# A change to a kernel

A Trainium2 kernel in Tile for eight cores. Each change is traced through the code before it is run; then its result is given, and at the end why.

## The kernel

This version passes the check below.

~~~python
import math
import ml_dtypes
import numpy as np
import concourse.bass as bass
from concourse import mybir
BF = mybir.dt.bfloat16
F32 = mybir.dt.float32
I32 = mybir.dt.int32
ALU = mybir.AluOpType
ACTF = mybir.ActivationFunctionType
AX = mybir.AxisListType
ALL8 = ("core_a", "core_b", "hbm")
GROUPS = [list(range(8))]
def input_shard_spec():
    return {
        "L0_ffn_w_gate": (ALL8, None),
        "L0_ffn_w_up": (ALL8, None),
        "L0_ffn_w_down": (None, ALL8),
        "L1_attn_q_b_w": (ALL8, None),
        "L1_attn_kv_b_w": (ALL8, None),
        "L1_attn_o_w": (None, ALL8),
        "L1_ffn_w_gate_up": (ALL8, None),
        "L1_ffn_w_proj": (None, ALL8),
    }
def _bf(a):
    return np.ascontiguousarray(a, dtype=np.float32).astype(ml_dtypes.bfloat16)
def _rope(dim):
    inv = 1.0 / 10000.0 ** (np.arange(0, dim, 2, dtype=np.float32) / dim)
    fr = np.outer(np.arange(1024, dtype=np.float32), inv)
    emb = np.concatenate([fr, fr], -1)
    return np.cos(emb), np.sin(emb)
def _rot_lhsT(dim):
    m = np.zeros((128, 128), np.float32)
    for p in range(128):
        d, base = p % dim, p - p % dim
        if d < dim // 2:
            m[base + d + dim // 2, p] = -1.0
        else:
            m[base + d - dim // 2, p] = 1.0
    return m
def _own_tokens(c):
    return np.array([128 * k + 16 * c + r for k in range(8) for r in range(16)])
def _tables():
    p = np.arange(128)
    c0, s0 = _rope(32)
    t0 = np.zeros((8, 128, 2, 128), np.float32)
    for c in range(8):
        tok = 128 * c + np.arange(128)
        t0[c, :, 0, :] = c0[tok][:, p % 32].T
        t0[c, :, 1, :] = s0[tok][:, p % 32].T
    c1, s1 = _rope(64)
    t1 = np.zeros((8, 128, 2 * 256 + 2 * 64 + 16), np.float32)
    for c in range(8):
        tok = _own_tokens(c)
        ct, st = c1[tok][:, p % 64].T, s1[tok][:, p % 64].T
        t1[c, :, 0:128], t1[c, :, 128:256] = ct, ct
        t1[c, :, 256:384], t1[c, :, 384:512] = st, st
        t1[c, :, 512:576] = c1[tok]
        sn = s1[tok].copy()
        sn[:, :32] *= -1.0
        t1[c, :, 576:640] = sn
        t1[c, :, 640:656] = -30000.0 * (p[:, None] > (16 * c + np.arange(16))[None, :])
    tri = -30000.0 * (p[:, None] > p[None, :])
    const = np.concatenate([np.eye(128), _rot_lhsT(32), _rot_lhsT(64), tri], axis=1)
    return _bf(t0), _bf(t1), _bf(const)
def kernel(tc, ins, outs):
    from contextlib import ExitStack
    nc = tc.nc
    with ExitStack() as es:
        E = mybir.EngineType
        es.enter_context(tc.manual_schedule(engines={E.PE, E.Activation, E.DVE, E.Pool, E.SP}))
        _body(tc, nc, ins, outs[0], es)
def _body(tc, nc, ins, out, es):
    from contextlib import ExitStack
    x_in = ins["L0_attn_hidden_states"]
    t0_np, t1_np, const_np = _tables()
    t0_d = nc.inline_tensor(t0_np, name="rope0")
    t1_d = nc.inline_tensor(t1_np, name="rope1")
    const_d = nc.inline_tensor(const_np, name="consts")
    V, A, P, T = nc.vector, nc.scalar, nc.gpsimd, nc.tensor
    top = es.enter_context(tc.sbuf_pool(name="top", bufs=1))
    st = es.enter_context(tc.sbuf_pool(name="st", bufs=2))
    pp = es.enter_context(tc.psum_pool(name="pp", bufs=2))
    def tl(shape, dt, name, pool=None):
        return (pool or top).tile(shape, dt, name=name)
    def psA(shape, dt=F32):
        return pp.tile(shape, dt, name="psA", tag="A")
    def psB(shape, dt=F32):
        return pp.tile(shape, dt, name="psB", tag="B")
    def psF(shape, dt=F32):
        return pp.tile(shape, dt, name="psF", tag="F")
    ffp = [tl([128, 8, 512], BF, "ff%d" % i) for i in range(6)]
    qabs = [tl([128, 8, 512], BF, "qabs%d" % h) for h in range(2)]
    qpe = tl([128, 8, 384], BF, "qpe")
    ckv_b = [tl([128, 8, 2, 128], BF, "ckv%d" % b) for b in range(2)]
    xres = [tl([128, 512], F32, "xres%d" % b) for b in range(2)]
    const = tl([128, 512], BF, "const")
    ident, rot32, rot64, tri = (const[:, i * 128:(i + 1) * 128] for i in range(4))
    t1 = tl([128, 656], BF, "t1")
    ones = tl([128, 128], BF, "ones")
    aT = tl([128, 4, 576], BF, "aT")
    q_send = [tl([128, 384], BF, "q_send%d" % h) for h in range(2)]
    qpe_send = tl([128, 384], BF, "qpe_send")
    wov_send = [tl([128, 512], BF, "wov_send%d" % h) for h in range(2)]
    ckv_send = [tl([128, 2, 128], BF, "ckv_send%d" % b) for b in range(2)]
    lnw = tl([128, 4], BF, "lnw")
    lnwf = tl([128, 4], F32, "lnwf")
    warm = tl([128, 512], BF, "warm")
    l0 = ExitStack()
    L0 = l0.enter_context(tc.sbuf_pool(name="L0", bufs=1))
    xbf = tl([128, 2, 512], BF, "xbf", L0)
    t0 = tl([128, 2, 128], BF, "t0", L0)
    q_all = tl([128, 8, 128], BF, "q_all", L0)
    k_all = tl([128, 8, 128], BF, "k_all", L0)
    v_all = tl([128, 8, 128], BF, "v_all", L0)
    vpad = [tl([128, 8, 128], BF, "vpad%d" % u, L0) for u in range(4)]
    at_send = tl([128, 8, 128], BF, "at_send", L0)
    at_all = tl([128, 8, 128], BF, "at_all", L0)
    f0_send = [tl([128, 512], BF, "f0_send%d" % i, L0) for i in range(6)]
    nat_f1 = tl([128, 3072], BF, "nat_f1")
    l0a = ExitStack()
    L0a = l0a.enter_context(tc.sbuf_pool(name="L0a", bufs=1))
    nat_w = {n: tl([128, 4, 512], BF, "nat_" + n, L0a) for n in "kqv"}
    wT = {n: tl([128, 4, 512], BF, "wT_" + n, L0a) for n in "kqv"}
    x0 = tl([128, 2, 512], BF, "x0", L0a)
    qk_send = {n: tl([128, 8, 128], BF, n + "_send", L0a) for n in "kq"}
    v_send = tl([128, 8, 128], BF, "v_send", L0a)
    nat_g = tl([128, 2, 512], BF, "nat_g", L0a)
    nat_u = tl([128, 2, 512], BF, "nat_u", L0a)
    nat_d = tl([128, 4, 256], BF, "nat_d", L0a)
    pid = nc.sync.partition_id()
    SP, AQ = nc.sync.dma_start, nc.scalar.dma_start
    wv = {n: ins["L0_attn_W" + n].rearrange("(a p) h -> p a h", p=128) for n in "kqvo"}
    xv = x_in.rearrange("b (c p) h -> c p b h", c=8)
    AQ(out=nat_w["k"][:], in_=wv["k"])
    AQ(out=const[:], in_=const_d[:, :])
    SP(out=x0[:], in_=xv[bass.ds(pid, 1)].rearrange("o p b h -> (o p) b h"))
    SP(out=nat_w["q"][:], in_=wv["q"])
    SP(out=t0[:], in_=t0_d[bass.ds(pid, 1)].rearrange("o p a t -> (o p) a t"))
    SP(out=nat_w["v"][:], in_=wv["v"])
    SP(out=nat_g[:], in_=ins["L0_ffn_w_gate"].rearrange("(a p) h -> p a h", p=128))
    SP(out=nat_u[:], in_=ins["L0_ffn_w_up"].rearrange("(a p) h -> p a h", p=128))
    SP(out=nat_d[:], in_=ins["L0_ffn_w_down"].rearrange("(a p) h -> p a h", p=128))
    V.memset(warm[:], 0.0)
    scr = st.tile([128, 8], F32, name="scr")
    A.activation(out=scr[:, 0:1], in_=warm[:, 0:1], func=ACTF.Exp)
    wps = psB([128, 512])
    for _ in range(14):
        T.matmul(wps[:], lhsT=warm[:, 0:128], rhs=warm[:], start=True, stop=True)
    mhalf = tl([128, 2], F32, "mhalf")
    P.memset(mhalf[:], -0.5)
    sel = tl([128, 2, 2], BF, "sel")
    P.memset(sel[:], 0.0)
    for b in range(2):
        for h in range(2):
            p_ = 64 - 64 * b + 32 * h
            P.memset(sel[p_:p_ + 1, b, h:h + 1], 1.0)
    P.memset(ones[:], 1.0)
    def rstd_of(var, eps, scale=1.0, n=1):
        r = st.tile([128, 2 * n], F32, name="rstd%d" % n, bufs=4)
        v, y = r[:, 0:n], r[:, n:2 * n]
        if isinstance(eps, float):
            P.tensor_scalar(out=v, in0=var, scalar1=scale, scalar2=eps, op0=ALU.mult, op1=ALU.add)
        else:
            P.tensor_tensor(out=v, in0=var, in1=eps, op=ALU.add)
        P.tensor_tensor(out=y, in0=v, in1=mhalf[:, 0:n], op=ALU.pow)
        return y
    def stats(src, mv):
        s = st.tile([128, 6], F32, name="bns", bufs=4)
        V.bn_stats(out=s[:], in_=src)
        V.bn_aggr(out=mv, in_=s[:])
    def ln_stats(src, eps=1e-5):
        mv = st.tile([128, 2], F32, name="mv", bufs=4)
        stats(src, mv[:])
        return mv[:, 0:1], rstd_of(mv[:, 1:2], eps)
    def ln_apply(dst, src, m, r):
        V.tensor_scalar(out=dst, in0=src, scalar1=m, scalar2=r, op0=ALU.subtract, op1=ALU.mult)
    def residual(b, psum, src, dst, fix=A):
        m, r = ln_stats(psum)
        yield
        V.scalar_tensor_tensor(out=dst, in0=psum, scalar=r, in1=src, op0=ALU.mult, op1=ALU.add)
        m2, r2 = ln_stats(dst)
        yield
        xn_b[b] = st.tile([128, 512], BF, name="xn")
        ln_apply(xn_b[b][:], dst, m2, r2)
        yield
        mr = st.tile([128, 1], F32, name="mr")
        if fix is A:
            V.tensor_scalar(out=mr[:], in0=m, scalar1=r, scalar2=-1.0, op0=ALU.mult, op1=ALU.mult)
            A.activation(out=dst, in_=dst, func=ACTF.Identity, bias=mr[:])
        else:
            P.tensor_tensor(out=mr[:], in0=m, in1=r, op=ALU.mult)
            P.tensor_scalar(out=dst, in0=dst, scalar1=mr[:], scalar2=None, op0=ALU.subtract)
    chains = []
    def tick(n=1):
        for _ in range(n):
            if chains:
                try:
                    next(chains[0])
                except StopIteration:
                    chains.pop(0)
    wo_y, xn_b, xT_b = {}, {}, {}
    def transp(xn, name, eng=None):
        xT = st.tile([128, 4, 128], BF, name=name)
        ps = psF([128, 4, 128], BF)
        for kt in range(4):
            T.transpose(out=ps[:, kt, :], in_=xn[:, kt * 128:(kt + 1) * 128], identity=ident)
        cp(eng or A, xT[:], ps[:])
        return xT
    def cp(eng, dst, src):
        if eng is A:
            A.copy(out=dst, in_=src)
        else:
            eng.tensor_copy(out=dst, in_=src)
    cc1_cm = tc.collective(
        replica_groups=GROUPS,
        shared_outs=[k_all[:], q_all[:], v_all[:], at_all[:]] + [t[:] for t in ffp] + [qabs[0][:, :, 0:384], qabs[1][:, :, 0:384], qpe[:]] + [t[:] for t in ckv_b],
        sems=16)
    cc1 = cc1_cm.__enter__()
    def bcast(cc, i, dst, src, a2a=False):
        if a2a:
            cc.remote_dma_broadcast_einops(dst, src, remote_sem=cc.sems[i], rearrange="R p S f -> S p R f")
        else:
            cc.remote_dma_broadcast_einops(dst, src, remote_sem=cc.sems[i], repeat="R p f -> S p R f")
        cc.wait_inc(cc.sems[i], 16, acquire=[dst])
    def w_transpose(n, engs):
        for hf in range(2):
            ps = psF([128, 4, 2, 128], BF)
            for a in range(2):
                for kt in range(4):
                    T.transpose(out=ps[:, kt, a, :], in_=nat_w[n][:, 2 * hf + a, kt * 128:(kt + 1) * 128], identity=ident)
            cp(engs[hf], wT[n][:, :, hf * 256:hf * 256 + 256].rearrange("p k (a f) -> p k a f", a=2), ps[:])
    w_transpose("k", (A, A))
    mv0 = st.tile([128, 2, 2], F32, name="mv0")
    for b in range(2):
        stats(x0[:, b, :], mv0[:, b, :])
    r0 = rstd_of(mv0[:, :, 1], 1e-5, 1.0, 2)
    xT0 = []
    xn0 = [st.tile([128, 512], BF, name="xn") for b in range(2)]
    for b in range(2):
        ln_apply(xn0[b][:], x0[:, b, :], mv0[:, b, 0:1], r0[:, b:b + 1])
    for _ in range(6):
        T.matmul(wps[:], lhsT=warm[:, 0:128], rhs=warm[:], start=True, stop=True)
    for b in range(2):
        xT0.append(transp(xn0[b], "xT", V))
    for u in range(4):
        P.memset(vpad[u][:], 0.0)
        c = (64 if u < 2 else 0) + 32 * (u % 2)
        P.memset(vpad[u][:, :, c:c + 32], 1.0)
    def qk_mm(n):
        ps = psA([128, 8, 128])
        for S in range(8):
            for kt in range(4):
                for b in range(2):
                    T.matmul(ps[64 * b:64 * b + 64, S, :], lhsT=wT[n][:, kt, S * 64:S * 64 + 64],
                             rhs=xT0[b][:, kt, :], start=kt == 0, stop=kt == 3)
        return ps
    def qk_ab(ps):
        ab = []
        for hf in range(2):
            raw = st.tile([128, 4, 128], BF, name="qk_raw", tag="qk_raw")
            cp(A, raw[:], ps[:, 4 * hf:4 * hf + 4, :])
            t = st.tile([128, 2, 4, 128], BF, name="qk_ab", tag="w2a", bufs=4)
            for i in range(2):
                V.tensor_tensor(out=t[:, i], in0=raw[:], in1=t0[:, i:i + 1, :].to_broadcast([128, 4, 128]), op=ALU.mult)
            ab.append(t)
        return ab
    def qk_rope(n, ab):
        for hf in range(2):
            ps2 = psB([128, 4, 128])
            for i, m in enumerate((ident, rot32)):
                T.matmul(ps2[:], lhsT=m, rhs=ab[hf][:, i], start=i == 0, stop=i == 1)
            cp(V if hf else A, qk_send[n][:, 4 * hf:4 * hf + 4, :], ps2[:])
    def v_proj(b):
        ps = psB([128, 512])
        for kt in range(4):
            T.matmul(ps[:], lhsT=xT0[b][:, kt, :], rhs=wT["v"][:, kt, :], start=kt == 0, stop=kt == 3)
        cp(A if b else V, v_send[:, :, b * 64:b * 64 + 64], ps[:].rearrange("p (s f) -> p s f", s=8))
    pk = qk_mm("k")
    w_transpose("q", (A, V))
    abk = qk_ab(pk)
    pq = qk_mm("q")
    w_transpose("v", (V, V))
    abq = qk_ab(pq)
    qk_rope("k", abk)
    bcast(cc1, 0, k_all[:], qk_send["k"][:], a2a=True)
    qk_rope("q", abq)
    bcast(cc1, 1, q_all[:], qk_send["q"][:], a2a=True)
    for b in range(2):
        v_proj(b)
    bcast(cc1, 2, v_all[:], v_send[:], a2a=True)
    for a in range(2):
        ps = psF([128, 2, 4, 128], BF)
        for i, w in enumerate((nat_g, nat_u)):
            for kt in range(4):
                T.transpose(out=ps[:, i, kt, :], in_=w[:, a, kt * 128:(kt + 1) * 128], identity=ident)
        for i in range(2):
            cp(A if i else V, f0_send[2 * a + i][:].rearrange("p (k f) -> p k f", k=4), ps[:, i])
    ps = psF([128, 2, 4, 128], BF)
    for i in range(2):
        for a in range(4):
            T.transpose(out=ps[:, i, a, :], in_=nat_d[:, a, i * 128:(i + 1) * 128], identity=ident)
    for i in range(2):
        cp(A if i else V, f0_send[4 + i][:].rearrange("p (k f) -> p k f", k=4), ps[:, i])
    for i in range(4):
        bcast(cc1, 3 + i, ffp[i][:], f0_send[i][:])
    l0a.close()
    L0b = l0.enter_context(tc.sbuf_pool(name="L0b", bufs=1, reuse_waits="tile"))
    kpad = [tl([128, 1024], BF, "kpad%d" % u, L0b) for u in range(4)]
    nat_w["o"] = tl([128, 4, 512], BF, "nat_o4", L0b)
    wo2 = tl([128, 4, 512], BF, "wo2", L0b)
    cat = [tl([128, 4, 128], BF, "cat%d" % b, L0b) for b in range(2)]
    nat_qb = tl([128, 2, 384], BF, "nat_qb", L0b)
    nat_qp = tl([128, 384], BF, "nat_qp", L0b)
    nat_kb = tl([128, 4, 128], BF, "nat_kb", L0b)
    nat_o = tl([128, 4, 256], BF, "nat_o", L0b)
    nat_qa = tl([128, 4, 512], BF, "nat_qa", L0b)
    nat_kva = tl([64, 512], BF, "nat_kva", L0b)
    for u in range(4):
        (V if u < 2 else P).memset(kpad[u][:], 0.0)
    SP(out=nat_w["o"][:], in_=wv["o"])
    SP(out=lnw[:, 0:3], in_=ins["L1_attn_q_a_ln_w"].rearrange("(a p) -> p a", p=128))
    SP(out=lnw[:, 3:4], in_=ins["L1_attn_kv_a_ln_w"].rearrange("(a p) -> p a", p=128))
    xs = x_in.rearrange("b (k c r) h -> c b k r h", k=8, c=8)
    for b in range(2):
        SP(out=xbf[:, b, :], in_=xs[bass.ds(pid, 1), b].rearrange("o k r h -> (o k) r h"))
    qb = ins["L1_attn_q_b_w"].rearrange("(h d) f -> d h f", h=2)
    SP(out=nat_qb[:], in_=qb[0:128])
    for h in range(2):
        SP(out=nat_qp[64 * h:64 * h + 64, :], in_=ins["L1_attn_q_b_w"][192 * h + 128:192 * h + 192, :])
    SP(out=nat_kb[:], in_=ins["L1_attn_kv_b_w"].rearrange("(a p) f -> p a f", p=128))
    SP(out=nat_qa[:, 0:3, :], in_=ins["L1_attn_q_a_w"].rearrange("(a p) f -> p a f", p=128))
    SP(out=nat_qa[:, 3, :], in_=ins["L1_attn_kv_a_w"][0:128, :])
    SP(out=nat_kva[:], in_=ins["L1_attn_kv_a_w"][128:192, :])
    SP(out=nat_o[:], in_=ins["L1_attn_o_w"].rearrange("(a p) f -> p a f", p=128))
    SP(out=t1[:], in_=t1_d[bass.ds(pid, 1)].rearrange("o p f -> (o p) f"))
    SP(out=nat_f1[:, 0:2048].rearrange("p (a h) -> p a h", a=4), in_=ins["L1_ffn_w_gate_up"].rearrange("(a p) h -> p a h", p=128))
    SP(out=nat_f1[:, 2048:3072].rearrange("p (a h) -> p a h", a=4), in_=ins["L1_ffn_w_proj"].rearrange("(a p) h -> p a h", p=128))
    defer = []
    def late(eng, dst, src):
        if eng is A:
            defer.append(lambda: cp(eng, dst, src))
        else:
            cp(eng, dst, src)
    def flush():
        while defer:
            defer.pop(0)()
    def side_wo(q):
        ps = psF([128, 2, 4, 128], BF)
        for i in range(2):
            for a in range(4):
                T.transpose(out=ps[:, i, a, :], in_=nat_w["o"][:, a, 256 * q + 128 * i:256 * q + 128 * i + 128], identity=ident)
        late(V, wo2[:, 2 * q:2 * q + 2, :].rearrange("p r (a f) -> p r a f", a=4), ps[:])
    def side_qa(a):
        ps = psF([128, 4, 128], BF)
        for kt in range(4):
            T.transpose(out=ps[:, kt, :], in_=nat_qa[:, a, kt * 128:(kt + 1) * 128], identity=ident)
        late(V, aT[:, :, a * 128:(a + 1) * 128], ps[:])
    def side_kva():
        ps = psF([128, 4, 64], BF)
        for kt in range(4):
            T.transpose(out=ps[:, kt, :], in_=nat_kva[:, kt * 128:(kt + 1) * 128], identity=ident[0:64, 0:64])
        late(V, aT[:, :, 512:576], ps[:])
    def side_qp():
        ps = psF([128, 3, 128], BF)
        for kt in range(3):
            T.transpose(out=ps[:, kt, :], in_=nat_qp[:, kt * 128:(kt + 1) * 128], identity=ident)
        V.tensor_tensor(out=qpe_send[:].rearrange("p (k f) -> p k f", k=3), in0=ps[:],
                        in1=lnwf[:, 0:3].unsqueeze(2).to_broadcast([128, 3, 128]), op=ALU.mult)
    def side_qabs(h):
        ps = psF([128, 3, 128])
        for kt in range(3):
            T.matmul(ps[:, kt, :], lhsT=nat_qb[:, h, kt * 128:(kt + 1) * 128], rhs=nat_kb[:, 2 * h, :], start=True, stop=True)
        V.tensor_tensor(out=q_send[h][:].rearrange("p (k f) -> p k f", k=3), in0=ps[:],
                     in1=lnwf[:, 0:3].unsqueeze(2).to_broadcast([128, 3, 128]), op=ALU.mult)
    oT = {}
    def side_oT(h):
        ps = psF([128, 4, 128], BF)
        for a in range(4):
            T.transpose(out=ps[:, a, :], in_=nat_o[:, a, h * 128:(h + 1) * 128], identity=ident)
        oT[h] = st.tile([128, 4, 128], BF, name="oT")
        late(V, oT[h][:], ps[:])
    def side_wov(h):
        ps = psF([128, 512])
        T.matmul(ps[:], lhsT=nat_kb[:, 2 * h + 1, :], rhs=oT[h][:], start=True, stop=True)
        V.tensor_scalar(out=wov_send[h][:], in0=ps[:], scalar1=lnwf[:, 3:4], scalar2=None, op0=ALU.mult)
    qsum = tl([128, 48], F32, "qsum")
    qscl = tl([128, 3, 48], BF, "qscl")
    def quant_sum(i):
        V.tensor_reduce(out=qsum[:, 8 * i:8 * i + 8], in_=nat_f1[:, 512 * i:512 * i + 512].rearrange("p (g e) -> p g e", e=64),
                        axis=AX.X, op=ALU.add, apply_absolute_value=True)
    def quant_scale():
        V.tensor_scalar(out=qscl[:, 0], in0=qsum[:], scalar1=1.0 / 64.0, scalar2=1e-8, op0=ALU.mult, op1=ALU.max)
        for k, f in ((1, 0.5), (2, -0.5)):
            V.tensor_scalar(out=qscl[:, k], in0=qscl[:, 0], scalar1=f, scalar2=None, op0=ALU.mult)
    def quant(i):
        g3 = nat_f1[:, 512 * i:512 * i + 512].rearrange("p (g e) -> p g e", e=64)
        qa = st.tile([128, 2, 8, 64], BF, name="qq", tag="w2a", bufs=4)
        bc = lambda k: qscl[:, k, 8 * i:8 * i + 8].unsqueeze(2).to_broadcast([128, 8, 64])
        V.tensor_tensor(out=qa[:, 0], in0=g3, in1=bc(1), op=ALU.is_gt)
        V.tensor_tensor(out=qa[:, 1], in0=g3, in1=bc(2), op=ALU.is_lt)
        P.tensor_tensor(out=qa[:, 0], in0=qa[:, 0], in1=qa[:, 1], op=ALU.subtract)
        P.tensor_tensor(out=g3, in0=qa[:, 0], in1=bc(0), op=ALU.mult)
    def f1_tr(i):
        ps = psF([128, 4, 128], BF)
        for kt in range(4):
            if i < 4:
                src = nat_f1[:, i * 512 + kt * 128:i * 512 + kt * 128 + 128]
            else:
                src = nat_f1[:, 2048 + kt * 256 + (i - 4) * 128:2048 + kt * 256 + (i - 4) * 128 + 128]
            T.transpose(out=ps[:, kt, :], in_=src, identity=ident)
        cp(V, f1_send[i][:].rearrange("p (k f) -> p k f", k=4), ps[:])
    side = []
    def fill(n=1):
        for _ in range(n):
            if side:
                side.pop(0)()
    sc0 = 1.0 / math.sqrt(32.0)
    def kv_pad(u):
        V.tensor_copy(out=kpad[u][32 * u:32 * u + 32, :].rearrange("p (r f) -> p r f", r=8), in_=k_all[32 * u:32 * u + 32, :, :])
        c = (0 if u < 2 else 64) + 32 * (u % 2)
        V.tensor_copy(out=vpad[u][:, :, c:c + 32], in_=v_all[:, :, 32 * u:32 * u + 32])
    for u in range(2):
        kv_pad(u)
    wps = psB([128, 512])
    for _ in range(9):
        T.matmul(wps[:], lhsT=warm[:, 0:128], rhs=warm[:], start=True, stop=True)
    chunks = {(0, 512, 1024): ((0,), (1,), (2,), (3,), (4,), (5, 7), (6,)), (0, 0, 512): ((0,), (1, 3), (2,)),
              (1, 512, 1024): ((0,), (1,), (2,), (3,), (4,), (5, 7), (6,)), (1, 256, 512): ((0, 1), (2, 3)), (1, 0, 256): ((0, 1),)}
    steps = []
    for (b, lo, hi), groups in chunks.items():
        for g in groups:
            pieces, off = [], 0
            for j in g:
                q0 = max(lo, 128 * j)
                pieces.append((j, q0, off, hi - q0))
                off += hi - q0
            steps.append((b, lo, hi, pieces, off, g is groups[0], g is groups[-1]))
    s_t, p_t, o_t = {}, {}, {}
    def qk0(i):
        b, lo, hi, pieces, _, _, _ = steps[i]
        s_t[i] = psA([128, 2, 512])
        for h in range(2):
            for j, q0, off, w in pieces:
                T.matmul(s_t[i][:, h, off:off + w], lhsT=kpad[2 * b + h][:, j * 128:(j + 1) * 128],
                         rhs=q_all[:, q0 // 128:hi // 128, :], start=True, stop=128 * j < lo)
                if 128 * j >= lo:
                    T.matmul(s_t[i][:, h, off:off + 128], lhsT=ident, rhs=tri, start=False, stop=True)
    def exp0(i):
        n = steps[i][4]
        p_t[i] = st.tile([128, 2, 512], BF, name="pT", tag="pT", bufs=3)
        A.activation(out=p_t[i][:, :, 0:n], in_=s_t[i][:, :, 0:n], func=ACTF.Exp, scale=sc0)
    def pv0(i):
        b, lo, hi, pieces, _, first, last = steps[i]
        if first:
            o_t[b, lo] = psB([128, 512])
        for k, (j, q0, off, w) in enumerate(pieces):
            for h in range(2):
                T.matmul(o_t[b, lo][:, q0 - lo:hi - lo], lhsT=vpad[2 * b + h][:, j, :], rhs=p_t[i][:, h, off:off + w],
                         start=(first and k == 0 and h == 0), stop=(last and k == len(pieces) - 1 and h == 1))
    o_sb, lrep = {}, {}
    def norm_a(b, lo, hi):
        o_sb[b, lo] = st.tile([128, 512], BF, name="o_sb", tag="w2a", bufs=4)
        late(A, o_sb[b, lo][:, 0:hi - lo], o_t[b, lo][:, 0:hi - lo])
    def norm_b(b, lo, hi):
        n = (hi - lo) // 128
        ps = psF([128, 8])
        for k in range(n):
            T.matmul(ps[:, 2 * k:2 * k + 2], lhsT=o_sb[b, lo][:, 128 * k:128 * k + 128], rhs=sel[:, b, :], start=True, stop=True)
        r = st.tile([128, 8], F32, name="l_r")
        V.reciprocal(out=r[:, 0:2 * n], in_=ps[:, 0:2 * n])
        lrep[b, lo] = st.tile([128, 4, 2, 2, 32], BF, name="lrep", tag="qk_raw")
        for d in range(2):
            V.tensor_copy(out=lrep[b, lo][:, 0:n, d], in_=r[:, 0:2 * n].rearrange("p (k h) -> p k h", h=2).unsqueeze(3).to_broadcast([128, n, 2, 32]))
    def norm_c(b, lo, hi):
        n = (hi - lo) // 128
        n0 = 64 * b
        ps = psF([128, 4, 128])
        for k in range(n):
            T.matmul(ps[:, k, :], lhsT=lrep[b, lo][:, k].rearrange("p d h f -> p (d h f)"), rhs=ident, start=True, stop=True)
        g = lo // 128
        V.tensor_tensor(out=at_send[n0:n0 + 64, :, 16 * g:16 * (g + n)].rearrange("p c (k r) -> p k c r", k=n),
                        in0=o_sb[b, lo][n0:n0 + 64, 0:hi - lo].rearrange("p (k c r) -> p k c r", k=n, c=8),
                        in1=ps[n0:n0 + 64, 0:n].rearrange("p k (c r) -> p k c r", c=8), op=ALU.mult)
    def wo_mm(b):
        av = at_all[64 * b:64 * b + 64].rearrange("p (m s) f -> p s m f", s=2)
        for d in range(2):
            V.tensor_copy(out=cat[b][64 * d:64 * d + 64], in_=av[:, d])
        wo_y[b] = psF([128, 512])
        for m in range(4):
            T.matmul(wo_y[b][:], lhsT=cat[b][:, m, :], rhs=wo2[:, m, :], start=m == 0, stop=m == 3)
        chains.append(residual(b, wo_y[b][:], xbf[:, b, :], xres[b][:], A if b else P))
    def send_at(b):
        bcast(cc1, 9 + b, at_all[64 * b:64 * b + 64], at_send[64 * b:64 * b + 64], a2a=True)
    side += [lambda q=q: side_wo(q) for q in range(2)] + [side_qp]
    side += [lambda h=h: side_qabs(h) for h in range(2)]
    side += [side_kva] + [lambda a=a: side_qa(a) for a in (3, 0, 1, 2)]
    side += [lambda h=h: side_oT(h) for h in range(2)] + [lambda h=h: side_wov(h) for h in range(2)]
    assert len(side) <= 15
    qk0(0)
    qk0(1)
    todo = {2: lambda: kv_pad(2), 3: lambda: kv_pad(3), 15: lambda: wo_mm(0)}
    V.tensor_copy(out=lnwf[:], in_=lnw[:])
    nrm = []
    for i, (b, lo, hi, pieces, _, first, last) in enumerate(steps):
        exp0(i)
        flush()
        if i + 2 < len(steps):
            qk0(i + 2)
        if nrm:
            nrm.pop(0)()
        elif i in todo:
            todo[i]()
        elif i > 3 and len(side) > 4:
            fill()
        pv0(i)
        if i >= 15:
            tick()
        if i == 12:
            send_at(0)
            for k in range(4, 6):
                bcast(cc1, 3 + k, ffp[k][:], f0_send[k][:])
        if last:
            norm_a(b, lo, hi)
            nrm += [lambda: None, lambda b=b, lo=lo, hi=hi: norm_b(b, lo, hi), lambda b=b, lo=lo, hi=hi: norm_c(b, lo, hi)]
            if lo == 0:
                nrm.pop(-3)
    flush()
    tick(9)
    while len(nrm) > 1:
        nrm.pop(0)()
    xT_b[0] = transp(xn_b[0], "xT", A)
    rest = side[:]
    side.clear()
    hT = {}
    def gu_steps(b, gw, uw):
        def step(g):
            ps = psA([128, 2, 4, 128])
            for i, w in enumerate((gw, uw)):
                for e in range(4):
                    for kt in range(4):
                        T.matmul(ps[:, i, e, :], lhsT=w(g, e, kt), rhs=xT_b[b][:, kt, :], start=kt == 0, stop=kt == 3)
            sg = st.tile([128, 4, 128], BF, name="sg", tag="sg", bufs=2)
            A.activation(out=sg[:], in_=ps[:, 0], func=ACTF.Silu)
            hT[b, g] = st.tile([128, 4, 128], BF, name="hT%d" % g)
            V.tensor_tensor(out=hT[b, g][:], in0=sg[:], in1=ps[:, 1], op=ALU.mult)
        return step
    def gu(b, gw, uw, post=None):
        f = gu_steps(b, gw, uw)
        for g in range(4):
            f(g)
            if post:
                post(b, g)
            tick()
            fill()
    def down(b, dw):
        y = psB([128, 512])
        for g in range(4):
            for e in range(4):
                T.matmul(y[:], lhsT=hT[b, g][:, e, :], rhs=dw(g, e), start=g + e == 0, stop=g + e == 6)
        return y
    f0g = lambda g, e, kt: ffp[2 * (g // 2)][:, 4 * (g % 2) + e, kt * 128:kt * 128 + 128]
    f0u = lambda g, e, kt: ffp[2 * (g // 2) + 1][:, 4 * (g % 2) + e, kt * 128:kt * 128 + 128]
    f0d = lambda g, e: ffp[4 + g // 2][:, 4 * (g % 2) + e, :]
    qaT, ql, qr, kn_b, qn_b = {}, {}, {}, {}, {}
    f = gu_steps(0, f0g, f0u)
    for g in range(4):
        f(g)
        if g == 0:
            nrm.pop(0)()
            send_at(1)
    while len(rest) > 2:
        rest.pop(0)()
    flush()
    wo_mm(1)
    tick()
    tick()
    tick()
    y0 = down(0, f0d)
    tick(9)
    while rest:
        rest.pop(0)()
    flush()
    for h in range(2):
        bcast(cc1, 11 + h, qabs[h][:, :, 0:384], q_send[h][:])
    bcast(cc1, 13, qpe[:], qpe_send[:])
    chains.append(residual(0, y0[:], xres[0][:], xres[0][:]))
    xT_b[1] = transp(xn_b[1], "xT", A)
    tick()
    l0.close()
    L1 = es.enter_context(tc.sbuf_pool(name="L1", bufs=1, reuse_waits="tile"))
    wov = [tl([128, 8, 512], BF, "wov%d" % h, L1) for h in range(2)]
    for b in range(2):
        qaT[b] = tl([128, 3, 128], BF, "qaT%d" % b, L1)
        ql[b] = tl([128, 16, 128], BF, "ql%d" % b, L1)
        qr[b] = tl([128, 8, 128], BF, "qr%d" % b, L1)
    kc = [tl([128, 1024], BF, "kc%d" % b, L1) for b in range(2)]
    kp = [[tl([128, 1024], BF, "kp%d%d" % (b, g), L1) for g in range(2)] for b in range(2)]
    f1_send = [tl([128, 512], BF, "f1_send%d" % i, L1) for i in range(6)]
    ckn = [tl([128, 8, 128], BF, "ckn%d" % b, L1) for b in range(2)]
    latn = [tl([128, 16, 128], BF, "latn%d" % b, L1) for b in range(2)]
    yout = [tl([128, 512], BF, "yout%d" % b, L1) for b in range(2)]
    y_all = qabs
    side += [lambda i=i: quant_sum(i) for i in range(6)]
    P_ms = [lambda b=b, g=g: P.memset(kp[b][g][64 - 64 * g:128 - 64 * g, :], 0.0) for b in range(2) for g in range(2)]
    gu(1, f0g, f0u, lambda b, g: P_ms[g]())
    tick(9)
    def kv_pre(b, pool=None):
        pk = (pool or psA)([128, 192])
        for kt in range(4):
            T.matmul(pk[:], lhsT=xT_b[b][:, kt, :], rhs=aT[:, kt, 384:576], start=kt == 0, stop=kt == 3)
        return pk
    def q_pre(b, pool=None):
        pq = (pool or psA)([128, 384])
        for kt in range(4):
            T.matmul(pq[:], lhsT=xT_b[b][:, kt, :], rhs=aT[:, kt, 0:384], start=kt == 0, stop=kt == 3)
        return pq
    def kv_norm(b, pk):
        sq = st.tile([128, 384], F32, name="sq", tag="w2a", bufs=4)
        ss = st.tile([128, 1], F32, name="ss")
        A.activation(out=sq[:, 0:128], in_=pk[:, 0:128], func=ACTF.Square, accum_out=ss[:])
        kp = st.tile([128, 2, 64], F32, name="kpr")
        V.tensor_tensor(out=kp[:, 0], in0=pk[:, 128:192], in1=t1[:, 512:576], op=ALU.mult)
        V.tensor_tensor(out=kp[:, 1, 0:32], in0=pk[:, 160:192], in1=t1[:, 576:608], op=ALU.mult)
        V.tensor_tensor(out=kp[:, 1, 32:64], in0=pk[:, 128:160], in1=t1[:, 608:640], op=ALU.mult)
        kn = st.tile([128, 256], BF, name="kn")
        V.tensor_tensor(out=kn[:, 128:256].rearrange("p (d f) -> p d f", d=2), in0=kp[:, 0:1].to_broadcast([128, 2, 64]),
                        in1=kp[:, 1:2].to_broadcast([128, 2, 64]), op=ALU.add)
        r1 = rstd_of(ss[:], 1e-6, 1.0 / 128.0)
        V.tensor_scalar(out=kn[:, 0:128], in0=pk[:, 0:128], scalar1=r1, scalar2=None, op0=ALU.mult)
        kn_b[b] = kn
    def q_norm(b, pq):
        sq = st.tile([128, 384], F32, name="sq", tag="w2a", bufs=4)
        ss = st.tile([128, 1], F32, name="ss")
        A.activation(out=sq[:], in_=pq[:], func=ACTF.Square, accum_out=ss[:])
        r2 = rstd_of(ss[:], 1e-6, 1.0 / 384.0)
        qn = st.tile([128, 384], BF, name="qn")
        V.tensor_scalar(out=qn[:], in0=pq[:], scalar1=r2, scalar2=None, op0=ALU.mult)
        qn_b[b] = qn
    def kv_send(b):
        ps = psF([128, 2, 128], BF)
        for i in range(2):
            T.transpose(out=ps[:, i, :], in_=kn_b[b][:, i * 128:(i + 1) * 128], identity=ident)
        A.copy(out=ckv_send[b][:], in_=ps[:])
        bcast(cc1, 14 + b, ckv_b[b][:].rearrange("p r a f -> p r (a f)"), ckv_send[b][:].rearrange("p a f -> p (a f)"))
    def q_T(b):
        ps = psF([128, 3, 128], BF)
        for i in range(3):
            T.transpose(out=ps[:, i, :], in_=qn_b[b][:, i * 128:(i + 1) * 128], identity=ident)
        A.copy(out=qaT[b][:], in_=ps[:])
    def q_lat(b, g):
        ps = psA([128, 8, 128])
        for e in range(8):
            h = 8 * g + e
            for kt in range(3):
                T.matmul(ps[:, e, :], lhsT=qabs[h % 2][:, h // 2, kt * 128:kt * 128 + 128], rhs=qaT[b][:, kt, :], start=kt == 0, stop=kt == 2)
        A.activation(out=ql[b][:, 8 * g:8 * g + 4, :], in_=ps[:, 0:4], func=ACTF.Copy, scale=lnwf[:, 3:4])
        V.tensor_scalar(out=ql[b][:, 8 * g + 4:8 * g + 8, :], in0=ps[:, 4:8], scalar1=lnwf[:, 3:4], scalar2=None, op0=ALU.mult)
    qab = {}
    def q_pe(b, g, pool=None):
        ps = (pool or psB)([128, 4, 128])
        for e in range(4):
            for kt in range(3):
                T.matmul(ps[:, e, :], lhsT=qpe[:, 4 * g + e, kt * 128:kt * 128 + 128], rhs=qaT[b][:, kt, :], start=kt == 0, stop=kt == 2)
        qab[b, g] = ab = st.tile([128, 2, 4, 128], BF, name="qp_ab")
        def out():
            for d in range(2):
                V.tensor_tensor(out=ab[:, d], in0=ps[:], in1=t1[:, 256 * d:256 * d + 128].unsqueeze(1).to_broadcast([128, 4, 128]), op=ALU.mult)
        out()
    def q_rope(b, g, pool=None):
        ps2 = (pool or psA)([128, 4, 128])
        for d, m in enumerate((ident, rot64)):
            T.matmul(ps2[:], lhsT=m, rhs=qab[b, g][:, d], start=d == 0, stop=d == 1)
        if pool:
            late(V, qr[b][:, 4 * g:4 * g + 4, :], ps2[:])
        else:
            A.copy(out=qr[b][:, 4 * g:4 * g + 4, :], in_=ps2[:])
    def k_sort(b):
        src = ckv_b[b][:].rearrange("p r a (k t) -> p a k r t", k=8)
        kk = lambda t: t.rearrange("p (k r t) -> p k r t", k=8, r=8)
        V.tensor_copy(out=kk(kc[b][:]), in_=src[:, 0])
        V.tensor_copy(out=kk(kp[b][0][0:64]), in_=src[0:64, 1])
        cp(A if b == 0 else P, kk(kp[b][1][64:128]), src[64:128, 1])
    def k_nat(b):
        ps = psF([128, 8, 128], BF)
        for j in range(8):
            T.transpose(out=ps[:, j, :], in_=kc[b][:, 128 * j:128 * j + 128], identity=ident)
        V.tensor_copy(out=ckn[b][:], in_=ps[:])
    xT_b[0] = transp(xn_b[0], "xT", A)
    pk = kv_pre(0)
    kv_norm(0, pk)
    pq = q_pre(0)
    q_norm(0, pq)
    A.activation(out=scr[:, 1:2], in_=warm[:, 0:1], func=ACTF.Exp)
    y1 = down(1, f0d)
    fill(10)
    kv_send(0)
    q_T(0)
    chains.append(residual(1, y1[:], xres[1][:], xres[1][:]))
    tick()
    for g in range(2):
        q_pe(0, g)
        tick()
        q_lat(0, g)
        tick()
    tick(9)
    xT_b[1] = transp(xn_b[1], "xT", A)
    pk = kv_pre(1, psB)
    kv_norm(1, pk)
    pq = q_pre(1, psB)
    q_norm(1, pq)
    for g in range(2):
        q_rope(0, g)
    kv_send(1)
    cc1_cm.__exit__(None, None, None)
    cc2_cm = tc.collective(replica_groups=GROUPS, shared_outs=[t[:] for t in wov] + [t[:] for t in ffp], sems=8)
    cc2 = cc2_cm.__enter__()
    for h in range(2):
        bcast(cc2, h, wov[h][:], wov_send[h][:])
    sc1 = 192.0 ** -0.5
    packs = tuple((j,) for j in range(8))
    steps1 = [(b, hf, n) for b in range(2) for hf in range(2) for n in range(8)]
    s1, p1, lat, acc, rl = {}, {}, {}, {}, {}
    def pieces1(n):
        off, res = 0, []
        for j in packs[n]:
            res.append((j, 16 * j, off, 128 - 16 * j))
            off += 128 - 16 * j
        return res
    def qk1(i):
        b, hf, n = steps1[i]
        s1[i] = psA([128, 2, 4, 128])
        for j, q0, off, w in pieces1(n):
            kt_ = lambda a: (kc[b], kp[b][0], kp[b][1])[a][:, 128 * j:128 * j + 128]
            for g in range(2):
                qlv = ql[b][:, 8 * hf:8 * hf + 8, q0:128].rearrange("p (m s) f -> p s m f", s=2)[:, g]
                T.matmul(s1[i][:, g, :, off:off + w], lhsT=kt_(0), rhs=qlv, start=True, stop=False)
                T.matmul(s1[i][:, g, :, off:off + 16], lhsT=ident, rhs=t1[:, 640:656].unsqueeze(1).to_broadcast([128, 4, 16]), start=False, stop=False)
                T.matmul(s1[i][:, g, :, off:off + w], lhsT=kt_(1 + g), rhs=qr[b][:, 4 * hf:4 * hf + 4, q0:128], start=False, stop=True)
    def exp1(i):
        b, hf, n = steps1[i]
        _, _, off, w = pieces1(n)[-1]
        if n == 0:
            acc[b, hf] = st.tile([128, 8, 128], BF, name="acc", tag="w2a", bufs=4)
            p = acc[b, hf]
        else:
            p = st.tile([128, 8, 128], BF, name="pT1", tag="pT", bufs=3)
        p1[i] = p
        A.activation(out=p[:, :, 0:off + w], in_=s1[i][:, :, :, 0:off + w].rearrange("p g m f -> p (g m) f"), func=ACTF.Exp, scale=sc1)
    def pv1(i):
        b, hf, n = steps1[i]
        if n == 0:
            lat[b, hf] = [psB([128, 4, 128]) for _ in range(2)]
        for j, q0, off, w in pieces1(n):
            for g in range(2):
                T.matmul(lat[b, hf][g][:, :, q0:128], lhsT=ckn[b][:, j, :], rhs=p1[i][:, 4 * g:4 * g + 4, off:off + w], start=j == 0, stop=j == 7)
        if n:
            a = acc[b, hf]
            for j, q0, off, w in pieces1(n):
                V.tensor_tensor(out=a[:, :, q0:128], in0=a[:, :, q0:128], in1=p1[i][:, :, off:off + w], op=ALU.add)
    lsb = {}
    def lat_out(b, hf):
        t = st.tile([128, 2, 4, 128], BF, name="latsb", tag="w2a", bufs=4)
        late(A, t[:, 0], lat[b, hf][0][:])
        V.tensor_copy(out=t[:, 1], in_=lat[b, hf][1][:])
        lsb[b, hf] = t
    def l_sum(b, hf):
        ps = psF([128, 8])
        for i in range(8):
            T.matmul(ps[:, i:i + 1], lhsT=acc[b, hf][:, i, :], rhs=ones[:, 0:1], start=True, stop=True)
        r = st.tile([128, 8], F32, name="rl")
        V.reciprocal(out=r[:], in_=ps[:])
        rb = st.tile([128, 8], BF, name="rlb")
        V.tensor_copy(out=rb[:], in_=r[:])
        rl[b, hf] = rb
    def l_bc(b, hf, g):
        ps = psF([128, 4, 128])
        for m in range(4):
            i = 4 * g + m
            T.matmul(ps[:, m, :], lhsT=rl[b, hf][:, i:i + 1].to_broadcast([128, 128]), rhs=ident, start=True, stop=True)
        V.tensor_tensor(out=latn[b][:, 8 * hf:8 * hf + 8, :].rearrange("p (m s) f -> p s m f", s=2)[:, g],
                        in0=lsb[b, hf][:, g], in1=ps[:], op=ALU.mult)
    y_o = {}
    def o_proj(b):
        y_o[b] = psF([128, 512])
        for h in range(16):
            T.matmul(y_o[b][:], lhsT=latn[b][:, h, :], rhs=wov[h % 2][:, h // 2, :], start=h == 0, stop=h == 15)
    side.clear()
    def q_lat1(g):
        ps = psF([128, 4, 128])
        for e in range(4):
            h = 4 * g + e
            for kt in range(3):
                T.matmul(ps[:, e, :], lhsT=qabs[h % 2][:, h // 2, kt * 128:kt * 128 + 128], rhs=qaT[1][:, kt, :], start=kt == 0, stop=kt == 2)
        V.tensor_scalar(out=ql[1][:, 4 * g:4 * g + 4, :], in0=ps[:], scalar1=lnwf[:, 3:4], scalar2=None, op0=ALU.mult)
    side += [lambda: q_T(1)]
    for g in range(2):
        side += [lambda g=g: q_pe(1, g, psF), lambda g=g: q_lat1(2 * g), lambda g=g: q_lat1(2 * g + 1), lambda g=g: q_rope(1, g, psF)]
    k_sort(0)
    k_nat(0)
    quant_scale()
    qk1(0)
    qk1(1)
    qsteps, tsteps = [1, 5, 9, 12, 17, 20], [7, 11, 15, 19, 23, 25]
    for i, (b, hf, n) in enumerate(steps1):
        exp1(i)
        flush()
        if i + 2 < len(steps1):
            qk1(i + 2)
        if i > 0 and i % 2 == 0:
            fill()
        pv1(i)
        if i in qsteps:
            quant(qsteps.index(i))
        if i in tsteps:
            t = tsteps.index(i)
            f1_tr(t)
            bcast(cc2, 2 + t, ffp[t][:], f1_send[t][:])
        if i == 26:
            cc2_cm.__exit__(None, None, None)
            cc3_cm = tc.collective(replica_groups=GROUPS, shared_outs=[t[:] for t in y_all], sems=2)
            cc3 = cc3_cm.__enter__()
        if i == 4:
            k_sort(1)
        if i == 6:
            k_nat(1)
        if n == 7:
            lat_out(b, hf)
        pb, ph = ((b, 0) if hf else (b - 1, 1))
        if pb >= 0:
            if n == 0:
                l_sum(pb, ph)
            if n in (1, 2):
                l_bc(pb, ph, n - 1)
        if (b, hf, n) == (1, 0, 4):
            o_proj(0)
            chains.append(residual(0, y_o[0][:], xres[0][:], xres[0][:], P))
        if n < 6:
            tick()
        if (b, hf, n) == (1, 1, 5):
            xT_b[0] = transp(xn_b[0], "xT")
    flush()
    f1g = lambda g, e, kt: ffp[g][:, e, kt * 128:kt * 128 + 128]
    f1u = lambda g, e, kt: ffp[g][:, 4 + e, kt * 128:kt * 128 + 128]
    f1d = lambda g, e: ffp[4 + g % 2][:, (4 * e + g) // 2, :]
    side.clear()
    side += [lambda: l_sum(1, 1), lambda: l_bc(1, 1, 0), lambda: l_bc(1, 1, 1)]
    s2t = {}
    def square(b, g):
        s2t[b, g] = st.tile([128, 4, 128], BF, name="s2", tag="w2a", bufs=4)
        P.tensor_tensor(out=s2t[b, g][:], in0=hT[b, g][:], in1=hT[b, g][:], op=ALU.mult)
    def ssq_mm(b):
        ps = psF([128, 1])
        for g in range(4):
            for e in range(4):
                T.matmul(ps[:], lhsT=s2t[b, g][:, e, :], rhs=ones[:, 0:1], start=g + e == 0, stop=g + e == 6)
        ev = st.tile([128, 1], F32, name="ev")
        V.tensor_scalar(out=ev[:], in0=ps[:], scalar1=1e-5 / 2048.0, scalar2=1e-5 * float(np.finfo(np.float32).eps), op0=ALU.mult, op1=ALU.add)
        return ev
    flush()
    gu(0, f1g, f1u, square)
    o_proj(1)
    chains.append(residual(1, y_o[1][:], xres[1][:], xres[1][:]))
    tick()
    def final(b, y, ev):
        m, r = ln_stats(y[:], ev[:])
        yield
        mr = st.tile([128, 1], F32, name="mr")
        t = st.tile([128, 512], F32, name="yt", tag="pT", bufs=3)
        V.tensor_tensor(out=mr[:], in0=m, in1=r, op=ALU.mult)
        V.scalar_tensor_tensor(out=t[:], in0=y[:], scalar=r, in1=xres[b][:], op0=ALU.mult, op1=ALU.add)
        V.tensor_scalar(out=yout[b][:], in0=t[:], scalar1=mr[:], scalar2=None, op0=ALU.subtract)
        bcast(cc3, b, y_all[b][:], yout[b][:])
    def store(b):
        ov = out[b].rearrange("(k c r) h -> c k r h", k=8, c=8)
        for R in range(8):
            (nc.sync if R % 2 else nc.scalar).dma_start(out=ov[R], in_=y_all[b][:, R, :])
    yd0 = down(0, f1d)
    tick(9)
    xT_b[1] = transp(xn_b[1], "xT", V)
    ev0 = ssq_mm(0)
    chains.append(final(0, yd0, ev0))
    gu(1, f1g, f1u, square)
    yd1 = down(1, f1d)
    ev1 = ssq_mm(1)
    chains.append(final(1, yd1, ev1))
    tick(9)
    cc3_cm.__exit__(None, None, None)
    store(0)
    store(1)
~~~

## The check

Each version is built for the chip and then run in the instruction-level simulator with its race detector on. The run must end, and the outputs must be finite and agree with the reference within bounds. A version can fail by a data race, a semaphore race, a deadlock, NaN or inf, wrong values, a read of memory that it has not written, or a refusal by the build. The simulator fills memory that was never written with NaN and refuses most reads of bytes that still belong to an earlier tile. Tile gives a tile its slot at its first write; tiles of one tag take their slots in the order in which the code first writes them, while other ready work may be reordered; a deadlock over slots is found when the kernel is built.

## Change 1, to the kernel above

~~~diff
--- before.py
+++ after.py
@@ -9,6 +9,7 @@
 ALU = mybir.AluOpType
 ACTF = mybir.ActivationFunctionType
 AX = mybir.AxisListType
+E = mybir.EngineType
 ALL8 = ("core_a", "core_b", "hbm")
 GROUPS = [list(range(8))]
 def input_shard_spec():
@@ -59,15 +60,14 @@
         sn = s1[tok].copy()
         sn[:, :32] *= -1.0
         t1[c, :, 576:640] = sn
-        t1[c, :, 640:656] = -30000.0 * (p[:, None] > (16 * c + np.arange(16))[None, :])
-    tri = -30000.0 * (p[:, None] > p[None, :])
+        t1[c, :, 640:656] = -1e30 * (p[:, None] > (16 * c + np.arange(16))[None, :])
+    tri = -1e30 * (p[:, None] > p[None, :])
     const = np.concatenate([np.eye(128), _rot_lhsT(32), _rot_lhsT(64), tri], axis=1)
     return _bf(t0), _bf(t1), _bf(const)
 def kernel(tc, ins, outs):
     from contextlib import ExitStack
     nc = tc.nc
     with ExitStack() as es:
-        E = mybir.EngineType
         es.enter_context(tc.manual_schedule(engines={E.PE, E.Activation, E.DVE, E.Pool, E.SP}))
         _body(tc, nc, ins, outs[0], es)
 def _body(tc, nc, ins, out, es):
@@ -191,6 +191,54 @@
         else:
             P.tensor_tensor(out=mr[:], in0=m, in1=r, op=ALU.mult)
             P.tensor_scalar(out=dst, in0=dst, scalar1=mr[:], scalar2=None, op0=ALU.subtract)
+    okt, okn, bad = {}, {}, {}
+    def check_rows(key, r, n):
+        if key not in okt:
+            okt[key] = tl([128, 16], BF, "ok%s" % key)
+            okn[key] = 0
+        c = st.tile([128, 8], F32, name="okc")
+        V.tensor_scalar(out=c[:, 0:n], in0=r, scalar1=1e-30, scalar2=1e20, op0=ALU.max, op1=ALU.min)
+        V.tensor_tensor(out=okt[key][:, okn[key]:okn[key] + n], in0=c[:, 0:n], in1=r, op=ALU.is_equal)
+        okn[key] += n
+    def flag_mm(key):
+        assert okn[key] == 16
+        ps = psF([128, 16])
+        T.matmul(ps[0:1, :], lhsT=ones[:, 0:1], rhs=okt[key][:], start=True, stop=True)
+        return ps
+    def flag_set(key, ps):
+        m = st.tile([1, 1], F32, name="okm")
+        bad[key] = tl([1, 1], I32, "bad%s" % key)
+        V.tensor_reduce(out=m[:], in_=ps[0:1, :], axis=AX.X, op=ALU.min)
+        V.tensor_scalar(out=bad[key][:], in0=m[:], scalar1=127.5, scalar2=None, op0=ALU.is_lt)
+    def guarded(key, redo):
+        f = nc.values_load(bad[key][0:1, 0:1], engines=[E.PE, E.Activation, E.DVE], min_val=0, max_val=1)
+        with tc.If(f > 0):
+            redo()
+    def safe_rows(nk, mm, scale):
+        halves = []
+        mx = st.tile([128, 4], F32, name="smx")
+        ls = st.tile([128, 4], F32, name="sls")
+        p = st.tile([128, 1024], BF, name="sp", tag="pT", bufs=3)
+        n2 = (nk + 511) // 512
+        for hf in range(n2):
+            ps = psF([128, 512])
+            w = min(512, nk - 512 * hf)
+            mm(hf, ps, w)
+            halves.append((ps, w))
+            V.tensor_reduce(out=mx[:, hf:hf + 1], in_=ps[:, 0:w], axis=AX.X, op=ALU.max)
+        V.tensor_reduce(out=mx[:, 2:3], in_=mx[:, 0:n2], axis=AX.X, op=ALU.max)
+        V.tensor_scalar(out=mx[:, 3:4], in0=mx[:, 2:3], scalar1=-scale, scalar2=None, op0=ALU.mult)
+        for hf, (ps, w) in enumerate(halves):
+            A.activation(out=p[:, 512 * hf:512 * hf + w], in_=ps[:, 0:w], func=ACTF.Exp, scale=scale, bias=mx[:, 3:4], accum_out=ls[:, hf:hf + 1])
+        V.tensor_reduce(out=ls[:, 2:3], in_=ls[:, 0:n2], axis=AX.X, op=ALU.add)
+        V.reciprocal(out=ls[:, 3:4], in_=ls[:, 2:3])
+        V.tensor_scalar(out=p[:, 0:nk], in0=p[:, 0:nk], scalar1=ls[:, 3:4], scalar2=None, op0=ALU.mult)
+        ps = psF([128, 8, 128], BF)
+        for j in range(nk // 128):
+            T.transpose(out=ps[:, j, :], in_=p[:, 128 * j:128 * j + 128], identity=ident)
+        pT = st.tile([128, 8, 128], BF, name="spT", tag="pT", bufs=3)
+        V.tensor_copy(out=pT[:, 0:nk // 128, :], in_=ps[:, 0:nk // 128, :])
+        return pT
     chains = []
     def tick(n=1):
         for _ in range(n):
@@ -472,9 +520,28 @@
         lrep[b, lo] = st.tile([128, 4, 2, 2, 32], BF, name="lrep", tag="qk_raw")
         for d in range(2):
             V.tensor_copy(out=lrep[b, lo][:, 0:n, d], in_=r[:, 0:2 * n].rearrange("p (k h) -> p k h", h=2).unsqueeze(3).to_broadcast([128, n, 2, 32]))
+        check_rows("a%d" % b, r[:, 0:2 * n], 2 * n)
+    def redo0(b):
+        for qt in range(8):
+            for h in range(2):
+                u = 2 * b + h
+                def mm(hf, ps, w):
+                    d = 128 * qt - 512 * hf
+                    if d > 0:
+                        T.matmul(ps[:, 0:min(d, w)], lhsT=q_all[:, qt, :], rhs=kpad[u][:, 512 * hf:512 * hf + min(d, w)], start=True, stop=True)
+                    if d < 512:
+                        T.matmul(ps[:, d:d + 128], lhsT=q_all[:, qt, :], rhs=kpad[u][:, 128 * qt:128 * qt + 128], start=True, stop=False)
+                        T.matmul(ps[:, d:d + 128], lhsT=tri, rhs=ident, start=False, stop=True)
+                pT = safe_rows(128 * qt + 128, mm, sc0)
+                ps = psF([128, 128])
+                for j in range(qt + 1):
+                    T.matmul(ps[:], lhsT=vpad[u][:, j, :], rhs=pT[:, j, :], start=j == 0, stop=j == qt)
+                r0_ = 64 * b + 32 * h
+                V.tensor_copy(out=at_send[r0_:r0_ + 32, :, 16 * qt:16 * qt + 16], in_=ps[r0_:r0_ + 32, :].rearrange("p (c r) -> p c r", c=8))
     def norm_c(b, lo, hi):
         n = (hi - lo) // 128
         n0 = 64 * b
+        fl = flag_mm("a%d" % b) if b == 0 and lo == 0 else None
         ps = psF([128, 4, 128])
         for k in range(n):
             T.matmul(ps[:, k, :], lhsT=lrep[b, lo][:, k].rearrange("p d h f -> p (d h f)"), rhs=ident, start=True, stop=True)
@@ -482,6 +549,8 @@
         V.tensor_tensor(out=at_send[n0:n0 + 64, :, 16 * g:16 * (g + n)].rearrange("p c (k r) -> p k c r", k=n),
                         in0=o_sb[b, lo][n0:n0 + 64, 0:hi - lo].rearrange("p (k c r) -> p k c r", k=n, c=8),
                         in1=ps[n0:n0 + 64, 0:n].rearrange("p k (c r) -> p k c r", c=8), op=ALU.mult)
+        if fl is not None:
+            flag_set("a%d" % b, fl)
     def wo_mm(b):
         av = at_all[64 * b:64 * b + 64].rearrange("p (m s) f -> p s m f", s=2)
         for d in range(2):
@@ -517,6 +586,7 @@
         if i >= 15:
             tick()
         if i == 12:
+            guarded("a0", lambda: redo0(0))
             send_at(0)
             for k in range(4, 6):
                 bcast(cc1, 3 + k, ffp[k][:], f0_send[k][:])
@@ -530,6 +600,8 @@
     while len(nrm) > 1:
         nrm.pop(0)()
     xT_b[0] = transp(xn_b[0], "xT", A)
+    fl = flag_mm("a1")
+    flag_set("a1", fl)
     rest = side[:]
     side.clear()
     hT = {}
@@ -568,6 +640,7 @@
         f(g)
         if g == 0:
             nrm.pop(0)()
+            guarded("a1", lambda: redo0(1))
             send_at(1)
     while len(rest) > 2:
         rest.pop(0)()
@@ -773,6 +846,9 @@
         rb = st.tile([128, 8], BF, name="rlb")
         V.tensor_copy(out=rb[:], in_=r[:])
         rl[b, hf] = rb
+        check_rows("b%d" % b, r[:], 8)
+    def flag1(b):
+        flag_set("b%d" % b, flag_mm("b%d" % b))
     def l_bc(b, hf, g):
         ps = psF([128, 4, 128])
         for m in range(4):
@@ -785,6 +861,24 @@
         y_o[b] = psF([128, 512])
         for h in range(16):
             T.matmul(y_o[b][:], lhsT=latn[b][:, h, :], rhs=wov[h % 2][:, h // 2, :], start=h == 0, stop=h == 15)
+    def redo1(b):
+        mk = st.tile([128, 8, 128], BF, name="smk", tag="w2a", bufs=4)
+        V.memset(mk[:], 0.0)
+        for j in range(8):
+            if j:
+                V.memset(mk[:, j, 0:16 * j], -1e30)
+            V.tensor_copy(out=mk[:, j, 16 * j:16 * j + 16], in_=t1[:, 640:656])
+        for h in range(16):
+            def mm(hf, ps, w):
+                T.matmul(ps[:], lhsT=ql[b][:, h, :], rhs=kc[b][:, 512 * hf:512 * hf + 512], start=True, stop=False)
+                T.matmul(ps[:], lhsT=qr[b][:, h // 2, :], rhs=kp[b][h % 2][:, 512 * hf:512 * hf + 512], start=False, stop=False)
+                for j in range(4):
+                    T.matmul(ps[:, 128 * j:128 * j + 128], lhsT=mk[:, 4 * hf + j, :], rhs=ident, start=False, stop=j == 3)
+            pT = safe_rows(1024, mm, sc1)
+            ps = psF([128, 128])
+            for j in range(8):
+                T.matmul(ps[:], lhsT=ckn[b][:, j, :], rhs=pT[:, j, :], start=j == 0, stop=j == 7)
+            V.tensor_copy(out=latn[b][:, h, :], in_=ps[:])
     side.clear()
     def q_lat1(g):
         ps = psF([128, 4, 128])
@@ -832,7 +926,10 @@
                 l_sum(pb, ph)
             if n in (1, 2):
                 l_bc(pb, ph, n - 1)
-        if (b, hf, n) == (1, 0, 4):
+        if (b, hf, n) == (1, 0, 3):
+            flag1(0)
+        if (b, hf, n) == (1, 0, 5):
+            guarded("b0", lambda: redo1(0))
             o_proj(0)
             chains.append(residual(0, y_o[0][:], xres[0][:], xres[0][:], P))
         if n < 6:
@@ -844,7 +941,7 @@
     f1u = lambda g, e, kt: ffp[g][:, 4 + e, kt * 128:kt * 128 + 128]
     f1d = lambda g, e: ffp[4 + g % 2][:, (4 * e + g) // 2, :]
     side.clear()
-    side += [lambda: l_sum(1, 1), lambda: l_bc(1, 1, 0), lambda: l_bc(1, 1, 1)]
+    side += [lambda: l_sum(1, 1), lambda: l_bc(1, 1, 0), lambda: (l_bc(1, 1, 1), flag1(1))]
     s2t = {}
     def square(b, g):
         s2t[b, g] = st.tile([128, 4, 128], BF, name="s2", tag="w2a", bufs=4)
@@ -859,6 +956,7 @@
         return ev
     flush()
     gu(0, f1g, f1u, square)
+    guarded("b1", lambda: redo1(1))
     o_proj(1)
     chains.append(residual(1, y_o[1][:], xres[1][:], xres[1][:]))
     tick()
~~~

### Trace

1. The hunks, in order.
   - `E` moves to module scope.
   - The masks `t1[..640:656]` and `tri` go from -30000 to -1e30, in bf16.
   - New helpers are `check_rows` (`ok*` in `top`, `okc` in `st`), `flag_mm` (psF), `flag_set` (`okm`, `bad*`), `guarded` (`values_load` plus `tc.If`) and `safe_rows` (psF; `smx`, `sls`; `sp` and `spT` under tag `pT`).
   - `norm_b` calls `check_rows`, `redo0` is added, and `norm_c` flags a0.
   - Loop step 12 gets `guarded("a0")`. After the loop comes `flag_mm("a1")`, and at g == 0 `guarded("a1")`.
   - `l_sum` calls `check_rows`, and `flag1` is added. `redo1` takes `smk` under tag `w2a`.
   - Second loop: `flag1(0)` at (1,0,3); the guard and `o_proj(0)` move to (1,0,5).
   - The tail gets `flag1(1)`, then `guarded("b1", ...)` after `gu(0, f1g, f1u, square)`.

2. Masks. Does -1e30 make NaN or inf? In `lhsT=ident, rhs=tri` the off-diagonal products are 0 × -1e30 = -0, and the sum stays near -1e30, finite in fp32. The Exp input is about -1.8e29 (or -7e28 with `sc1`), and the Trainium skill describes a saturation result far negative, which is 0 for exp. In `redo0`, `lhsT=tri, rhs=ident` gives out[m,n] = tri[n,m], masked where key n > query m, which is the right orientation. Closed.

3. Flag counts, a0. `assert okn[key] == 16` must hold at `flag_mm`. Steps by chunk: (0,512) is 0–6, (0,0) is 7–9, (1,512) is 10–16, (1,256) is 17–18, (1,0) is 19. Chunk (0,512) ends at i = 6: filler at 7, `norm_b` at 8, `norm_c` at 9. Chunk (0,0) ends at 9 with its filler popped: `norm_b` at 10, `norm_c` at 11. Each `norm_b` adds 2n = 8 columns, so 16 are present at 11. The guard at i = 12 follows `flag_set`. Closed.

4. Flag counts, a1. `norm_b(1,512)` runs at 18 and `norm_c` at 19. After 19 the list is [none, b256, c256, b0, c0]. `while len(nrm) > 1` runs all but c0, so the columns are 8 + 4 + 4 = 16 before `flag_mm("a1")`. For b0: `l_sum(0,0)` at (0,1,0) and `l_sum(0,1)` at (1,0,0) give 8 + 8 before `flag1(0)` at (1,0,3). For b1: `l_sum(1,0)` at (1,1,0) and `l_sum(1,1)` as the first fill, with `flag1(1)` in the third fill. Closed.

5. Is the flag zero on ordinary data? `c` is `r` clamped to [1e-30, 1e20]; an in-range fp32 value is unchanged, so `is_equal` gives 1. The ones column sums 128 rows to 128, the minimum is 128, `is_lt 127.5` gives 0, and the branch is not taken. The branch bodies must still be scheduled and given slots at build.

6. Space. Growth is small but the total is near the limit, so it is added up.
   - `top`: 104320 before, plus four `ok` and four `bad` tiles at 32 bytes = 104576.
   - `st`: 40448 in the large tags plus 1024 in small ones = 41472; `okc`, `okm`, `smx`, `sls` add 4 × 64 = 256, giving 41728. `sp`, `spT` and `smk` are 2048 bytes each, the existing size of `pT` and `w2a`.
   - `L0` 27136 plus `L0a` 38912 = 66048; `L0b` (28928) and `L1` (62976) are smaller phases.
   - Total 212352, against about 212,800. It fits by about 450 bytes.

7. PSUM. Tag A takes 2 × 2 banks, B 2, F 2: all 8. In `safe_rows` two halves hold both F slots; the transpose tile follows their last readers, the two Exps. The PV tile is next and waits only on earlier readers inside the body. In `norm_c`, `fl` and `ps` are two F tiles; `flag_set` reads `fl` in the same function with no third F tile between. Closed.

8. Engine legality. `redo0`, `redo1` and `safe_rows` issue on T, V and A only, matching the three engines in `values_load`. No Pool instruction touches PSUM. `V.tensor_tensor` in `check_rows` reads two SBUF tiles. The at_send copy keeps partitions `r0_` to `r0_ + 32` on both sides. How `tc.If` treats the remaining engines is not printed and carries no weight here.

9. Tag `pT` (3 slots). At i = 12 the guard comes after `pv0(12)`, and p_t[13] is not yet written, so `sp` and `spT` alternate among released slots. In `redo1(0)` at i = 21, `pv1(21)` has been issued before the guard. Closed.

10. Tag `w2a` (4 slots) at `redo1(0)`, (1,0,5). Live: `acc[1,0]`, until `l_sum` at (1,1,0). `lsb[0,1]` was last read by `l_bc` at n = 2, and the quant tile of i = 20 is read out by its own Pool operations. One to two slots are held, so `smk` finds one free. Closed.

11. Tag `w2a` at `redo1(1)`. Before it, `gu(0, f1g, f1u, square)` runs `post(b, g)` for g = 0..3, and each executes `s2t[b, g] = st.tile([128, 4, 128], BF, name="s2", tag="w2a", bufs=4)` followed by its first write on Pool. That makes four tiles: s2t[0,0] to s2t[0,3]. Who reads them last? Only `lhsT=s2t[b, g][:, e, :]` in `ssq_mm(0)`. In code order:
    - `gu(0, ...)` takes all four slots;
    - `guarded("b1", lambda: redo1(1))`;
    - `o_proj(1)`, `down(0, f1d)`, `xT_b[1]`;
    - `ev0 = ssq_mm(0)`, the first read of any s2 tile.

12. Can `smk` find a slot? `mk = st.tile([128, 8, 128], BF, name="smk", tag="w2a", bufs=4)` is first written by `V.memset(mk[:], 0.0)` inside the If. It is the fifth `w2a` tile while four are unreleased. Its slot needs the PE matmuls of `ssq_mm(0)`. Those stand behind the If on PE, whose body holds `lhsT=mk[:, 4 * hf + j, :]`, which needs the memset. `manual_schedule` names PE and DVE, and an If is one discrete unit that outside instructions do not enter. So the memset waits for `ssq_mm(0)`, and `ssq_mm(0)` waits for the memset: a cycle. An untaken branch does not remove it, because slots are assigned when the kernel is built.

13. Could the earlier lsb or acc tiles give a slot instead? `lsb[1,1]` is read by `l_bc(1,1,1)` at the third fill and `acc[1,1]` by `l_sum` at the first; their slots are among those the four s2 tiles take. With only four in the tag, all are s2 once g = 3 has run.

14. Weighing. Masks, flag counts, space (about 450 bytes spare) and PSUM close. The slot cycle at `guarded("b1")` holds on every schedule, since it rests on four live tiles whose release lies behind it and a fifth that its body asks for. Forecast: the build reports a deadlock over `w2a` slots.

Verdict before the run: it deadlocks (chance of passing: 4 in 100).

### Result

The version deadlocked.

~~~text
concourse.bass_interp.DeadlockException: Deadlock detected!
Tile smk_4389 (needed by I-4388, BassTileConditionalBlock from kernel.py::215) is waiting for a slot of tag 'w2a' of pool 'st' (bufs=4); all of that tag's slots are held by s2_4223, s2_4278, s2_4323, s2_4374.
If the tiles on a line above must be live at the same time, raise bufs= for their tag or give some of them another tag.
Core 0, ins I-5159, InstMatmult from kernel.py::863 deadlocked waiting for instruction I-4452, InstTensorCopy from kernel.py::881 to complete in instruction I-5159
Core 0, ins I-5159, InstMatmult from kernel.py::863 deadlocked waiting for instruction I-5149, InstMatmult from kernel.py::880 to start in instruction I-5159
Core 0, ins I-5159, InstMatmult from kernel.py::863 deadlocked waiting for instruction I-4388, BassTileConditionalBlock from kernel.py::215 to start in instruction I-5159
Core 0, ins I-5160, InstMatmult from kernel.py::863 deadlocked waiting for instruction I-4499, InstTensorCopy from kernel.py::881 to complete in instruction I-5160
Core 0, ins I-5160, InstMatmult from kernel.py::863 deadlocked waiting for instruction I-5159, InstMatmult from kernel.py::863 to start in instruction I-5160
Core 0, ins I-5160, InstMatmult from kernel.py::863 deadlocked waiting for instruction I-5149, InstMatmult from kernel.py::880 to start in instruction I-5160
Core 0, ins I-5161, InstMatmult from kernel.py::863 deadlocked waiting for instruction I-5160, InstMatmult from kernel.py::863 to start in instruction I-5161
Core 0, ins I-5162, InstMatmult from kernel.py::863 deadlocked waiting for instruction I-4593, In
~~~

## Trying a fix

Steps 11 and 12 found it: smk_4389 is the `mk` tile of `redo1(1)`, and s2_4223, s2_4278, s2_4323 and s2_4374 are the four `square` tiles. I-5159 is an `o_proj(1)` matmul queued behind block I-4388. The mask needs a tag free at both guards; `pT` is.

~~~diff
--- before.py
+++ after.py
@@ -863,5 +863,5 @@
             T.matmul(y_o[b][:], lhsT=latn[b][:, h, :], rhs=wov[h % 2][:, h // 2, :], start=h == 0, stop=h == 15)
     def redo1(b):
-        mk = st.tile([128, 8, 128], BF, name="smk", tag="w2a", bufs=4)
+        mk = st.tile([128, 8, 128], BF, name="smk", tag="pT", bufs=3)
         V.memset(mk[:], 0.0)
         for j in range(8):
~~~

At both `redo1` guards every earlier `pT` tile has had its last reader issued, so `smk` gets one of three slots. `sp` and `spT` then alternate in the other two, each released by matmuls or transposes of the previous head. All three are 2048 bytes, so the spare bytes stay. The remaining risk is a fault in the conditional blocks that the build deadlock hid. Chance of passing: 77 in 100.

The patched version passed the check.

The run confirms that with the mask in `pT` the build orders both `redo1` blocks, and that the outputs agree with the reference; the patched version was not run on a chip. The patch cures the fault: the cyclic request for a fifth `w2a` tile is gone. It keeps the whole change and adds no bytes. The passing run does not show that a `redo` arm was taken, so their arithmetic stays unproven.

## Why change 1 failed

The deciding rule is the language's: an If is scheduled as one unit, so every slot its body asks for must come free without work that stands behind the block on an engine that is in manual order and that the block uses, here PE. It holds at build, whether or not the arm is ever taken. The passing kernel also kept four `s2` tiles until `ssq_mm(0)`, but wrote no `w2a` tile between `gu(0, f1g, f1u, square)` and that reader.

On a chip. The build stops while the instructions are being ordered, so no program exists and nothing reaches a chip.

The trace in hindsight. The forecast of a deadlock over `w2a` slots was right, and steps 11 and 12 decided it. The message names the holders and the waiter that they predicted.

The recount of step 6 gives 104576 + 41728 + 66048 = 212352, which is about 450 bytes under about 212,800. Steps 3 and 4 give 16 columns for each flag key, as stated.

The patched version passes with one tag altered, so for the check the doubts over masks, flags, space and PSUM close as the trace left them. No result printed shows that the redo arms were taken; their arithmetic is therefore not shown by a run. Step 8 left the treatment of other engines by `tc.If` open, and the verdict did not use it.

To carry over. When a conditional block gains a tile in a shared tag, count the tiles of that tag still live where the block stands, and check that those whose last reader stands behind the block, on an engine that is in manual order and that the block uses, leave free the slots that the block asks for. The count applies even to an arm that ordinary data never takes.
